# A change to a kernel

A Trainium2 kernel in raw Bass. Each change is traced through the code before it is run; then its result is given, and at the end why.

## The inputs

The reference program's inputs, by name, type and shape:

~~~text
x: float32 [8, 256, 512]
ctx_2048: float32 [8, 256, 512]
L0_xattn_ssm_kernel: float32 [32, 512]
L0_xattn_D: float32 [32]
L0_ffn_w1: float32 [2048, 512]
L0_ffn_b1: float32 [2048]
L0_ffn_w2: float32 [512, 2048]
L0_ffn_b2: float32 [512]
L1_xattn_context_lens: int32 [1]
L1_xattn_Wq: float32 [512, 512]
L1_xattn_bq: float32 [512]
L1_xattn_gq: float32 [512]
L1_xattn_Wk: float32 [512, 512]
L1_xattn_bk: float32 [512]
L1_xattn_gk: float32 [512]
L1_xattn_Wv: float32 [512, 512]
L1_xattn_bv: float32 [512]
L1_xattn_Wk_img: float32 [512, 512]
L1_xattn_bk_img: float32 [512]
L1_xattn_gk_img: float32 [512]
L1_xattn_Wv_img: float32 [512, 512]
L1_xattn_bv_img: float32 [512]
L1_xattn_Wo: float32 [512, 512]
L1_xattn_bo: float32 [512]
L1_ffn_wa: float32 [512, 16]
L1_ffn_rg: float32 [16, 512, 256]
L1_ffn_rgb: float32 [16, 256]
L1_ffn_rw1: float32 [16, 512, 256]
L1_ffn_rb1: float32 [16, 256]
L1_ffn_rw2: float32 [16, 256, 512]
L1_ffn_rb2: float32 [16, 512]
L1_ffn_sg: float32 [2, 512, 256]
L1_ffn_sgb: float32 [2, 256]
L1_ffn_sw1: float32 [2, 512, 256]
L1_ffn_sb1: float32 [2, 256]
L1_ffn_sw2: float32 [2, 256, 512]
L1_ffn_sb2: float32 [2, 512]
~~~

## The kernel

This version passes the check below. Parts that the changes do not touch are left out, as marked.

~~~python
from contextlib import ExitStack, contextmanager
import numpy as np
import concourse.bass as bass
from concourse import mybir
from concourse.alu_op_type import AluOpType as ALU
ACT = mybir.ActivationFunctionType
AX = mybir.AxisListType
F32 = mybir.dt.float32
BF16 = mybir.dt.bfloat16
I32 = mybir.dt.int32
U32 = mybir.dt.uint32
P = 128
B, S, D = 8, 256, 512
TOK = B * S
NT = TOK // P
DC = D // P
TPB = S // P
FF = 2048
FC = FF // P
# ... lines 20 to 26 left out
ROUND = 12582912.0
class Link:
    def __init__(self, engine, sem):
        self.engine, self.sem, self.start, self.n, self.i, self.per = engine, sem, 0, 0, None, 0
    def at(self):
        return self.start + self.n if self.i is None else self.i * self.per + (self.start + self.n)
    def __call__(self, instruction, wait=True):
        instruction.then_inc(self.sem, 1)
        self.n += 1
        if wait:
            self.engine.wait_ge(self.sem, self.at())
# ... lines 38 to 47 left out
class Ahead:
    def __init__(self, ctxT, raw, vbias, rows, kw, vw, source):
        self.ctxT, self.raw, self.vbias, self.rows, self.kw, self.vw, self.source = ctxT, raw, vbias, rows, kw, vw, source
class Kernel:
    def __init__(self, nc, ins, out, scratch, ctx):
        self.nc, self.ins, self.out, self.scratch = nc, ins, out, scratch
        sb = lambda name, shape, dt: ctx.enter_context(nc.sbuf_tensor(name, shape, dt))
        self.x = None
        self.ident = sb("ident", [P, P], F32)
        self.ident_b = sb("ident_b", [P, P], BF16)
        self.reverse = sb("reverse", [P, P], F32)
        self.ones = sb("ones", [P, P], F32)
        self.small = sb("small", [P, 8], F32)
        self.pow_half = sb("pow_half", [P, NT], F32)
        self.vectors = sb("vectors", [P, 24], F32)
        self.w1T = self.w2T = None
        self.last_stored = ctx.enter_context(nc.semaphore("last_keys_stored"))
        self.open_semaphores, self.semaphores = ExitStack(), []
    def semaphore(self, name):
        self.semaphores.append(self.open_semaphores.enter_context(self.nc.semaphore(name)))
        return self.semaphores[-1]
# ... lines 69 to 75 left out
PIECES = FF * D // P // PIECE
# ... lines 77 to 80 left out
def stage_transposes(k, ctxT, qT):
    nc = k.nc
    with ExitStack() as ctx:
        sb = lambda name, shape, dt: ctx.enter_context(nc.sbuf_tensor(name, shape, dt))
# ... lines 85 to 87 left out
        mean = sb("t_mean", [P, NT], F32)
# ... lines 89 to 96 left out
        sem = k.semaphore
# ... lines 98 to 118 left out
        def _(pool):
            pool.memset(k.small[:, 0:3], ROUND).then_inc(made, 1)
            pool.memset(k.small[:, 3:4], LN_EPS).then_inc(made, 1)
            pool.memset(k.small[:, 4:5], -ROUND).then_inc(made, 1)
# ... lines 123 to 168 left out
        def _(dve):
# ... lines 170 to 174 left out
            for i in range(4):
                tiles = quarter(i)
                dve.wait_ge(x_loaded[i], 16)
                for t in range(4 * i, 4 * i + 4):
                    link(dve.bn_stats(stats[:, t, :], k.x[:, t, :]), wait=False)
# ... lines 180 to 195 left out
def stage_long_conv(k, ctxT, q_and_out, tern):
# ... lines 197 to 201 left out
    with ExitStack() as ctx:
        sb = lambda name, shape, dt: ctx.enter_context(nc.sbuf_tensor(name, shape, dt))
# ... lines 204 to 212 left out
        total, sums, inv = sb("w_total", [P, 2 * PIECES], F32), sb("w_sums", [P, 2], F32), sb("w_inv", [P, 2], F32)
        sem = k.semaphore
        raw_loaded = [sem(f"w_loaded{i}") for i in range(RAW_PIECES)]
        abs_summed, inv_ready, scaled, rounded, dve_step = (sem(f"w_{n}") for n in ("abs", "inv", "scaled", "round", "dve"))
# ... lines 217 to 238 left out
        def _(act):
# ... lines 240 to 250 left out
            def scale(n):
# ... lines 252 to 254 left out
                act.activation(piece, piece, ACT.Identity, bias=k.small[:, 2:3], scale=inv[:, n // PIECES:n // PIECES + 1]).then_inc(scaled, 1)
            def sign(n):
                m = n + 2 * PIECES
                act.wait_ge(scaled, n + 1)
# ... lines 259 to 262 left out
            def repeat_k(h):
                if h >= 2:
                    act.wait_ge(kv_ready, 2 * (h - 1))
                act.activation(halves(kx[h % 2]), twice(ctxT, h), ACT.Copy).then_inc(kx_ready, 1)
            def repeat_q(h):
                if h >= 2:
                    act.wait_ge(prod_ready, 3 * (h - 1))
                act.activation(halves(qx[h % 2]), twice(q_and_out, h), ACT.Copy).then_inc(qx_ready, 1)
            def extend_y(h):
                act.wait_ge(conv_done, h + 1)
                y = blocks(Y[h % 2])
                act.activation(y[:, :, 1:, 0:WIDE - 1], y[:, :, 1:, HD0:HD0 + WIDE - 1], ACT.Copy).then_inc(y_extended, 1)
# ... lines 275 to 324 left out
        def _(dve):
            link = Link(dve, dve_step)
            def weight_scales():
                link(dve.tensor_reduce(sums[:, :], total_at(), AX.X, ALU.add))
                link(dve.tensor_scalar(k.small[:, 0:2], sums[:, :], 1.0 / (FF * D), W_EPS, ALU.mult, ALU.max))
                dve.reciprocal(inv[:, :], k.small[:, 0:2]).then_inc(inv_ready, 1)
# ... lines 331 to 371 left out
def known(n):
    return isinstance(n, int)
# ... lines 374 to 381 left out
BIAS_ROWS = 96
FIRST_TILES = slice(0, 4)
OTHER_TILES = slice(4, NT)
LOWEST = -3.4028234663852886e38
class TileScales:
    def __init__(self, stats, sb):
        self.stats = stats
        self.mean, self.quant, self.dequant, self.hi, self.lo, self.var, self.tmp, self.rstd = (
            sb(f"ffn_{n}", [P, NT], F32) for n in ("mean", "quant", "dequant", "hi", "lo", "var", "tmp", "rstd"))
    def variance(self, link, engine, tiles):
        mean, var, tmp = self.mean[:, tiles], self.var[:, tiles], self.tmp[:, tiles]
        part = lambda n: self.stats[:, tiles, n]
# ... lines 394 to 402 left out
    def offsets(self, link, engine, tiles):
        link(engine.tensor_tensor(self.hi[:, tiles], self.hi[:, tiles], self.mean[:, tiles], ALU.subtract))
        link(engine.tensor_tensor(self.lo[:, tiles], self.mean[:, tiles], self.lo[:, tiles], ALU.subtract))
    def inverse_root(self, k, pool, tiles):
        return pool.tensor_tensor(self.rstd[:, tiles], self.var[:, tiles], k.pow_half[:, tiles], ALU.pow)
    def normalised(self, link, engine, tiles):
        link(engine.tensor_tensor(self.hi[:, tiles], self.hi[:, tiles], self.rstd[:, tiles], ALU.mult))
        link(engine.tensor_tensor(self.lo[:, tiles], self.lo[:, tiles], self.rstd[:, tiles], ALU.mult))
    def quantisers(self, k, link, dve, tiles):
        link(dve.scalar_tensor_tensor(self.hi[:, tiles], self.hi[:, tiles], ACT_EPS, self.lo[:, tiles], ALU.max, ALU.max))
# ... lines 413 to 425 stand in the diff
            sem(f"e_{n}") for n in ("staged", "transposed", "added", "seen", "dve", "first"))
        b_loaded, parts_made = k.semaphore("e_bload"), k.semaphore("e_parts")
        block = ctx.enter_context(nc.Block())
        @block.sync
        def _(sp):
            for dst, name, n in ((b1, "L0_ffn_b1", FF), (b2, "L0_ffn_b2", D)):
# ... lines 432 to 434 left out
        def _(act):
            def copy_weights(n):
# ... lines 437 to 441 left out
                else:
                    dst = k.w2T[:, :].rearrange("p (c d) -> p c d", c=FC)[:, g % 2 * 8:g % 2 * 8 + 8, g // 2 * P:(g // 2 + 1) * P]
                    src = ps_n[:, :, :]
                act.activation(dst, src, ACT.Copy).then_inc(w_copied, 1)
            for t in range(NT):
                act.wait_ge(transposed, t + 1)
                act.activation(part[t % 4][:, :, :], outT[:, :, t * P:(t + 1) * P], ACT.Copy).then_inc(staged, 1)
                if t >= 2:
# ... lines 450 to 459 stand in the diff
            parts(pool.tensor_copy(b1_parts[middle, :], b1[middle, :]))
            parts(pool.tensor_copy(b1_parts[low, :], b1[low, :]))
            parts(pool.tensor_tensor(b1[low, :], b1[low, :], b1_parts[low, :], ALU.subtract))
            parts(pool.tensor_copy(b1_parts[low, :], b1[low, :]))
            pool.wait_ge(added, FIRST_TILES.stop + 4)
            pool.wait_ge(seen, 2 * FIRST_TILES.stop)
            scales.variance(parts, pool, FIRST_TILES)
            parts(scales.inverse_root(k, pool, FIRST_TILES))
# ... lines 468 to 473 stand in the diff
            def turn_weights(n):
                g = n % PIECES
                if n >= 3:
                    pe.wait_ge(w_copied, n - 2)
                for j in range(8):
                    c, a = (j // 2, j % 2) if n < PIECES else (j, 0)
                    col = g * PIECE + (a * D + c * P if n < PIECES else c * P)
                    last = pe.transpose(ps_w[n % 3][:, j, :], tern[n // PIECES][:, col:col + P], k.ident_b[:, :])
                last.then_inc(w_turned, 1)
            for t in range(NT):
                pe.wait_ge(staged, t + 1)
                pe.wait_ge(added, t + 1)
                for c in range(DC):
# ... lines 487 to 492 stand in the diff
            dve.sem_inc(added, 4)
            for t in range(NT):
                dve.wait_ge(transposed, t + 5)
                dve.tensor_tensor_reduce(k.x[:, t, :], k.x[:, t, :], ps[t % 4][:, :], 1.0, LOWEST, ALU.add, ALU.max,
                                         scales.hi[:, t:t + 1]).then_inc(added, 1)
# ... lines 498 to 521 stand in the diff
        warm = sb("f_warm", [P, 1], F32)
        d_raw = [sb(f"f_draw{i}", [P, F2 * D], F32) for i in range(2)]
        d_parts = [sb(f"f_dparts{i}", [P, 2, F2 * D], BF16) for i in range(2)]
        col = lambda p, c: sc[p][:, c:c + 1]
        psT = ctx.enter_context(nc.psum_tensor("ps_fT", [P, DC, P], BF16))
        psH = ctx.enter_context(nc.psum_tensor("ps_fH", [P, DC, 512], F32))
        psQ = [ctx.enter_context(nc.psum_tensor(f"ps_fQ{i}", [P, 8, P], BF16)) for i in range(2)]
# ... lines 529 to 538 stand in the diff
        rows_zeroed, ahead_loaded, ahead_high = (sem(n) for n in ("rz", "ahl", "ahh"))
        first_batch = ahead.ctxT[:, :, 0:S]
        half = lambda side: slice(side * (D // 2), (side + 1) * (D // 2))
        block = ctx.enter_context(nc.Block())
        tile = lambda t: k.x[:, bass.ds(t, 1), :]
        one = lambda a, t: a[:, bass.ds(t, 1)]
        mean, quant, dequant = scales.mean, scales.quant, scales.dequant
        others_var, others_rstd = sem("ov"), sem("ors")
        GROUPS = (FIRST_TILES, OTHER_TILES)
        runs = lambda j: not known(j) or 0 <= j < NT
        later = lambda j: not known(j) or j >= 2
        def steps(engine, step, link=None, per=0):
# ... lines 551 to 559 left out
        def _(sp):
# ... lines 561 to 565 left out
            def load_ahead():
                for raw, name in zip(ahead.raw, ("L1_xattn_Wk_img", "L1_xattn_Wv_img")):
                    sp.dma_start(raw, k.ins[name].rearrange("(c p) n -> p c n", p=P)).then_inc(ahead_loaded, 16)
                sp.dma_start(ahead.vbias[:, :], broadcast_rows(k.ins["L1_xattn_bv_img"], D)).then_inc(ahead_loaded, 16)
                rows = ahead.rows
                sp.wait_ge(rows_zeroed, 1)
                for place, name in (("bk", "L1_xattn_bk_img"), ("gk", "L1_xattn_gk_img"), ("bq", "L1_xattn_bq"), ("gq", "L1_xattn_gq")):
                    sp.dma_start(rows[ROWS[place]:ROWS[place] + DC, :], k.ins[name].rearrange("(c p) -> c p", p=P)).then_inc(ahead_loaded, 16)
                for place, name in (("sgb", "L1_ffn_sgb"), ("sb1", "L1_ffn_sb1")):
                    for e in range(2):
                        row = ROWS[place] + 2 * e
                        sp.dma_start(rows[row:row + 2, :], k.ins[name][e, :].rearrange("(c p) -> c p", p=P)).then_inc(ahead_loaded, 16)
# ... lines 578 to 586 left out
                sp.wait_ge(d_stored[i], 16 * E_N // 2)
            sp.wait_ge(ahead_loaded, 16 * 11)
        @block.vector
        def _(dve):
            link = Link(dve, dve_step)
# ... lines 592 to 599 stand in the diff
                scales.offsets(link, dve, OTHER_TILES)
            def other_quantisers():
# ... lines 602 to 620 stand in the diff
            def centre(t, p):
                dve.wait_ge(gelu_done, t + 1)
                link(dve.tensor_scalar(col(p, NEG_MEAN), col(p, SUM), -1.0 / FF, None, ALU.mult))
                dve.tensor_scalar(h[p][:, :], h[p][:, :], col(p, NEG_MEAN), None, ALU.add).then_inc(centred, 1)
            def farthest(t, p):
                dve.wait_ge(centred, t + 1)
                link(dve.tensor_reduce(col(p, AMAX), h[p][:, :], AX.X, ALU.max, apply_absolute_value=True), wait=False)
            def scale_of(t, p):
# ... lines 629 to 633 left out
                link(dve.tensor_scalar(one(out_scale, t), col(p, AMAX), 1.0 / 127.0, k.small[:, 1:2], ALU.mult, ALU.mult), wait=False)
            def round_h(t, p):
                dve.wait_ge(h_scaled, t + 1)
                dve.tensor_scalar(qb[p][:, :], h[p][:, :], ROUND, None, ALU.subtract).then_inc(qb_ready, 1)
            def add_y(t, p):
# ... lines 639 to 642 left out
                dve.scalar_tensor_tensor(tile(t), psY[:, :].unsqueeze(1), one(out_scale, t), tile(t), ALU.mult, ALU.add)\
                   .then_inc(y_added, 1)
            def low_of_batch():
                dve.wait_ge(ahead_high, 1)
                dve.tensor_tensor(ahead.source[1][:, :, :], first_batch, ahead.source[0][:, :, :], ALU.subtract)
            def low_of_keys(side):
                dve.wait_ge(ahead_high, 2 + side)
                dve.tensor_tensor(ahead.kw[:, 1, :, half(side)], ahead.raw[0][:, :, half(side)], ahead.kw[:, 0, :, half(side)],
                                  ALU.subtract)
            def low_of_values():
# ... lines 653 to 666 stand in the diff
                    low_of_batch()
                    low_of_keys(0)
                if known(n) and n == NT + 1:
                    low_of_keys(1)
                    low_of_values()
                if runs(n - 2):
                    add_y(n - 2, p)
                if runs(n):
                    round_h(n, p)
                if runs(n + 1):
# ... lines 677 to 683 left out
        def _(act):
            def copy_qaT(t, p):
                act.wait_ge(qaT_psum, t + 1)
                act.activation(qaT[p][:, :, :], psT[:, :, :], ACT.Copy).then_inc(qaT_ready, 1)
            def copy_inverse(group, pieces):
                act.wait_ge(parts_psum, group + 1)
                for first, last in pieces:
                    act.activation(inverse_rows[0:BIAS_ROWS, first:last, :],
                                   psQ[first // 8][0:BIAS_ROWS, first % 8:first % 8 + last - first, :], ACT.Copy).then_inc(rows_ready, 1)
            def gelu(t, p):
                act.wait_ge(h_psum, t + 1)
                if later(t):
                    act.wait_ge(qb_ready, t - 1)
                act.activation(h[p][:, :], psH[:, :, :].rearrange("p f n -> p (f n)"), ACT.Gelu, scale=one(dequant, t),
                               accum_out=col(p, SUM)).then_inc(gelu_done, 1)
# ... lines 699 to 705 left out
            def copy_qbT(t, p):
                act.wait_ge(qbT_psum, t * 2 + 1)
                act.activation(qbT[p][:, 0:8, :], psQ[0][:, :, :], ACT.Copy).then_inc(qbT_ready[0], 1)
# ... lines 709 to 712 left out
            def step(n, p):
                if runs(n + 1):
                    gelu(n + 1, 1 - p)
                if runs(n):
                    scale(n, p)
                if runs(n + 1):
                    square(n + 1, 1 - p)
                if runs(n):
# ... lines 721 to 730 stand in the diff
            act.wait_ge(ahead_loaded, 16 * 11)
            for side in range(2):
                act.activation(ahead.kw[:, 0, :, half(side)], ahead.raw[0][:, :, half(side)], ACT.Copy).then_inc(ahead_high, 1)
# ... lines 734 to 740 stand in the diff
                pool.tensor_tensor(tile(t), tile(t), b2[:, :].unsqueeze(1), ALU.add).then_inc(biased, 1)
            def inverse_root(t):
                pool.wait_ge(var_ready, t + 1)
                pool.tensor_tensor(col(t % 2, RSTD), col(t % 2, VAR), k.pow_half[:, 0:1], ALU.pow).then_inc(rstd_ready, 1)
# ... lines 745 to 754 left out
            scales.inverse_root(k, pool, OTHER_TILES).then_inc(others_rstd, 1)
# ... lines 756 to 765 left out
        def _(pe):
            def transpose_qa(t, p):
                pe.wait_ge(qa_ready, t + 1)
                if not known(t) or t:
                    pe.wait_ge(qaT_ready, t)
                for c in range(DC):
                    last = pe.transpose(psT[:, c, :], qa[p][:, c * P:(c + 1) * P], k.ident_b[:, :])
                last.then_inc(qaT_psum, 1)
            def turn_inverse(group):
                pe.wait_ge(parts_ready, group + 1)
                tiles = GROUPS[group]
                for t in range(tiles.start, tiles.stop):
                    last = pe.transpose(psQ[t // 8][0:BIAS_ROWS, t % 8, :], inverse_parts[:, t, :], k.ident_b[:, :])
                last.then_inc(parts_psum, 1)
            def up(t, p):
                pe.wait_ge(qaT_ready, t + 1)
# ... lines 782 to 788 stand in the diff
                                  start=(c == 0), stop=False)
                if known(t) and t < 2:
                    pe.wait_ge(rows_ready, 1 + 2 * t)
                for f in range(DC):
                    last = pe.matmul(psH[:, f, :], inverse_rows[0:BIAS_ROWS, bass.ds(t, 1), :].rearrange("p o t -> p (o t)"),
                                     b1_parts[0:BIAS_ROWS, f * 512:(f + 1) * 512], start=False, stop=True)
                last.then_inc(h_psum, 1)
# ... lines 796 to 803 left out
            def down(t, p):
                if not known(t) or t:
                    pe.wait_ge(y_added, t)
                for c in range(FC):
                    if c % 8 == 0:
                        pe.wait_ge(qbT_ready[c // 8], t + 1)
                    last = pe.matmul(psY[:, :], qbT[p][:, c, :], k.w2T[:, c * D:(c + 1) * D],
                                     start=(c == 0), stop=(c == FC - 1))
                last.then_inc(y_psum, 1)
            def step(n, p):
                if runs(n + 1):
# ... lines 815 to 821 stand in the diff
            steps(pe, step)
RMS_EPS = 1e-6
HEADS, HD = 16, 32
HC = P // HD
# ... lines 826 to 834 left out
        instruction = pe.matmul(out, stationary[a], moving[b], start=first and n == 0, stop=last and n == 2)
# ... lines 836 to 846 left out
        last = pe.matmul(out[:, t:t + 1], folded[:, t * P:(t + 1) * P], k.ones[:, 0:1], start=True, stop=True)
# ... lines 848 to 854 left out
        last = dve.tensor_scalar(diag[:, t, :], k.ident[:, :], r[:, t:t + 1], None, ALU.mult)
    return last
def stage_keys_values(k, ahead, qw, ow, vectors, ks, v_hi, v_lo, x_mean, x_rstd, qs, kb, k_hi, k_lo):
    nc = k.nc
    with ExitStack() as ctx:
        sb = lambda name, shape, dt: ctx.enter_context(nc.sbuf_tensor(name, shape, dt))
        parts = lambda name: tuple(sb(f"kv_{name}{h}", [P, DC, S], BF16) for h in ("hi", "lo"))
        key_sources = [ahead.source, parts("c1"), parts("c2")]
        query_source = parts("cq")
        ctxT, kw, vw, raw, rows, vbias = ahead.ctxT, ahead.kw, ahead.vw, ahead.raw, ahead.rows, ahead.vbias
# ... lines 865 to 877 left out
        sem = lambda name: k.semaphore(("k_" + name))
        c_high, c_low, k_psum, v_psum, squared, sum_psum, var_ready, r_ready, diag_ready, r_psum = (
            sem(n) for n in ("ch", "cl", "kp", "vp", "sq", "sp", "vr", "rr", "di", "rp"))
# ... lines 881 to 921 left out
        def _(sp):
            def store(i):
# ... lines 924 to 926 left out
                for j, part in enumerate((k_hi[p], k_lo[p], k_hi[p])):
                    target = ks[b:b + 1, j * HD:(j + 1) * HD, :, :, :].rearrange("o d h c s -> (o h) d (c s)")
                    sp.dma_start(target, part[:, :, :].rearrange("p c s -> p (c s)")).then_inc(done, 16)
            def stack(i):
                p = i % 2
                for j, (part, ready) in enumerate(((k_hi[p], k_high), (k_hi[p], k_high), (k_lo[p], k_low))):
                    sp.wait_ge(ready, i + 1)
                    for h in range(HC):
                        sp.dma_start(qs[batch(i)][j * HD:(j + 1) * HD, h, :, :], part[h * HD:(h + 1) * HD, :, :]).then_inc(q_stacked, 16)
# ... lines 936 to 951 left out
        def _(act):
            def split_source(i):
                hi = source(i)[0]
                if is_key(i):
                    if batch(i) >= 3:
                        act.wait_ge(v_psum, 2 * (batch(i) - 2))
                    act.activation(hi[:, :, :], ctxT[:, :, at(batch(i))], ACT.Copy).then_inc(c_high, 1)
                else:
                    if batch(i):
                        act.wait_ge(k_psum, 2 * (ITEMS.index(("q", batch(i) - 1)) + 1))
                    for t in range(TPB):
                        act.wait_ge(xt_psum, batch(i) * TPB + t + 1)
                        act.activation(hi[:, :, t * P:(t + 1) * P], psX[t][:, :].rearrange("p (c t) -> p c t", c=DC),
                                       ACT.Copy).then_inc(c_high, 1)
# ... lines 966 to 977 left out
            def values_high(b, t):
                act.wait_ge(v_full, b * 2 + (t + 1))
                act.activation(vtile(v_hi, b, t), heads(vf[t][:, :]), ACT.Copy).then_inc(v_high, 1)
            def high(i, p):
# ... lines 982 to 987 left out
                act.activation(k_hi[p][:, :, :], u[p][:, :, :], ACT.Copy).then_inc(k_high, 1)
            def split_weights(n):
                act.wait_ge(w_loaded[n], 16)
                act.activation(late[n][1][:, 0, :, :], late[n][2], ACT.Copy).then_inc(w_high, 1)
# ... lines 992 to 1007 left out
        def _(dve):
# ... lines 1009 to 1039 left out
            def low(i, p):
# ... lines 1041 to 1061 left out
            dve.tensor_copy(vectors[:, :], psW[:, 0:vectors.shape[1]]).then_inc(vectors_ready, 1)
# ... lines 1063 to 1103 left out
        def _(pe):
# ... lines 1105 to 1146 left out
            pe.transpose(psW[:, :], rows[:, :], k.ident[:, :]).then_inc(rows_turned, 1)
# ... lines 1148 to 1160 left out
def stage_attention(k, ks, v_hi, v_lo, qw, ow, vectors, x_mean, x_rstd, stats, qs, kb, ahead):
    nc = k.nc
    with ExitStack() as ctx:
        sb = lambda name, shape, dt: ctx.enter_context(nc.sbuf_tensor(name, shape, dt))
# ... lines 1165 to 1190 left out
        sem = lambda name: k.semaphore(("at_" + name))
# ... lines 1192 to 1196 left out
        sum_psum, var_ready, r_ready, diag_ready, r_psum = (sem(n) for n in ("sup", "var", "rr", "di", "rp"))
# ... lines 1198 to 1215 left out
        def _(sp):
# ... lines 1217 to 1220 left out
            for b, u in STEPS:
# ... lines 1222 to 1229 left out
                if u == 2 and queried(q):
                    sp.wait_ge(st_psum, (q - 1) * G)
                    for j, part in enumerate((q_hi, q_hi, q_lo)):
                        if j != 1:
                            sp.wait_ge((q_high, q_low)[j // 2], nth(q) + 1)
                        for h in range(HC):
                            sp.dma_start(qs[q % 2][j * HD:(j + 1) * HD, h, :, :], part[h * HD:(h + 1) * HD, :, :]).then_inc(stacked, 16)
# ... lines 1237 to 1555 left out
SETS = 4
# ... lines 1557 to 1567 left out
def stage_router(k, stats, xaff, sgu, sd, down_bias, kept):
    nc = k.nc
    with ExitStack() as ctx:
        sb = lambda name, shape, dt: ctx.enter_context(nc.sbuf_tensor(name, shape, dt))
        two = lambda name, shape, dt: [sb(f"{name}{i}", shape, dt) for i in range(2)]
        wa = sb("r_wa", [P, DC, E_N], F32)
        mean, var, tmp, rstd, gain, shift = (sb(f"r_{n}", [P, NT], F32) for n in ("mean", "var", "tmp", "rstd", "gain", "shift"))
        xn, xT = two("r_xn", [P, D], F32), two("r_xT", [P, DC, P], F32)
        rows = [sb(f"r_rows{i}", [P, 2, D], BF16) for i in range(SETS)]
# ... lines 1577 to 1586 left out
        sem = lambda name: k.semaphore(("r_" + name))
        wa_loaded, dve_step, var_ready, rstd_ready, xn_ready, added, x_psum, xT_ready, x_high, x_low, logits, exped = (
            sem(n) for n in ("wa", "dve", "var", "rstd", "xn", "add", "xp", "xT", "xh", "xl", "log", "ex"))
        bias_zeroed, bias_loaded, bias_high, x_stored, scaled = (sem(n) for n in ("bz", "bl", "bh", "xst", "sca"))
# ... lines 1591 to 1630 left out
        def _(dve):
# ... lines 1632 to 1634 left out
            def scales(n, tiles):
# ... lines 1636 to 1712 left out
def stage_route_and_shared(k, xaff, sgu, sd, down_bias, xT, W, bias_rows, expert, token, target, weight, e_rows, e_yo, fetched, late_shares):
    nc = k.nc
    with ExitStack() as ctx:
        sb = lambda name, shape, dt: ctx.enter_context(nc.sbuf_tensor(name, shape, dt))
# ... lines 1717 to 1732 left out
        both = table_of()
        before = sb("s_before", [P, P], F32)
# ... lines 1735 to 1779 left out
        sem = lambda name: k.semaphore(("s_" + name))
        consts, both_ready, counted, dve_step, slots_ready, scattered = (sem(n) for n in ("co", "bo", "ct", "dve", "sl", "sc"))
        gu_psum, gelu_done, y_full, y_high, y_low, d_psum, d_added = (
# ... lines 1783 to 2004 left out
        def _(act):
            def load_xT(i):
                act.dma_start(xT[i % 2][:, :, :, :].rearrange("p s h d -> p s (h d)"), turned_dram[EARLY[i], :, :, :]).then_inc(xT_loaded[i % 2], 16)
            def keep_shares():
                act.wait_ge(cols_turned, 2)
                act.activation(sharesT[0:K_ROWS, 0:NT // 2, :], turned_shares(0)[0:K_ROWS, :, :], ACT.Copy).then_inc(shares_ready, 1)
                act.activation(late_shares[0:K_ROWS, :, :], turned_shares(1)[0:K_ROWS, 0:2 * ST, :], ACT.Copy).then_inc(shares_ready, 1)
                act.activation(sharesT[0:K_ROWS, NT // 2:, :], turned_shares(1)[0:K_ROWS, 2 * ST:, :], ACT.Copy).then_inc(shares_ready, 1)
            act.activation(warm[:, :], k.small[:, 2:3], ACT.Gelu)
            def raw_highs(n):
# ... lines 2015 to 2017 left out
                act.activation(W_half(n, 0), raw_at(n), ACT.Copy).then_inc(raw_high, 1)
            for i in range(CN):
                halves = range(2 * FIRST_E[i], 2 * FIRST_E[i + 1])
                quarter = lambda n: halves[len(halves) * n // 4:len(halves) * (n + 1) // 4]
                for e in range(SH_N):
# ... lines 2023 to 2028 left out
                    last.then_inc(gelu_done, 1)
# ... lines 2030 to 2038 left out
                    act.activation(y_hi[:, e, :, :], gf[e][:, :, :], ACT.Copy).then_inc(y_high, 1)
# ... lines 2040 to 2096 left out
def stage_experts(k, out, sgu, sd, down_bias, shares, late_xT, late_loaded, W, bias_rows, expert, token, target, weight, rows, yo, fetched, stored):
    nc = k.nc
    with ExitStack() as ctx:
        sb = lambda name, shape, dt: ctx.enter_context(nc.sbuf_tensor(name, shape, dt))
        two = lambda name, shape, dt: [sb(f"{name}{i}", shape, dt) for i in range(2)]
        parts = [a[:, :] for a in two("e_parts", [P, 2 * F2 * D], BF16)]
# ... lines 2103 to 2113 left out
        sem = lambda name: k.semaphore(("e_" + name))
        rows_loaded, x_stored, _ = fetched
        parts_loaded = [sem(f"wl{i}") for i in range(2)]
        x_psum, x_high, x_low, g_psum, u_psum, gelu_done, y_full, y_high, y_low, d_psum, out_ready, w1_ready = (
# ... lines 2118 to 2140 left out
        part = lambda j, h: parts[j % 2].rearrange("p (h c d) -> p h c d", h=2, c=F2)[:, h, :, :]
# ... lines 2142 to 2159 left out
        def _(sp):
            for j in range(NBLK):
# ... lines 2162 to 2164 left out
                sp.dma_start(parts[j % 2], expert_down_parts(k)[bass.ds(e, 1), :, :].rearrange("o p n -> (o p) n")).then_inc(parts_loaded[j % 2], 16)
# ... lines 2166 to 2182 left out
        def _(act):
            def out_rows(j):
# ... lines 2185 to 2189 left out
                act.activation(yo[j % 2], psD[j % 2][:, :], ACT.Copy, scale=weight[:, j:j + 1]).then_inc(out_ready, 1)
            def gelu(j):
# ... lines 2192 to 2198 left out
                last.then_inc(gelu_done, 1)
            def x_split(j):
# ... lines 2201 to 2203 left out
                act.activation(xT[j % 2][:, 0, :, :], psX[0][:, :, :], ACT.Copy).then_inc(x_high, 1)
            def y_split(j):
# ... lines 2206 to 2208 left out
                act.activation(y_hi[j % 2][:, :, :], y[j % 2][:, :, :], ACT.Copy).then_inc(y_high, 1)
# ... lines 2210 to 2219 left out
            for i in range(len(LATE)):
                for e in range(SH_N):
# ... lines 2222 to 2231 left out
                    act.activation(late_hi[:, e, :, :], gf[e], ACT.Copy).then_inc(late_high, 1)
        @block.vector
        def _(dve):
# ... lines 2235 to 2245 left out
            def gate(j):
                dve.wait_ge(gelu_done, j + 1)
# ... lines 2248 to 2405 left out
def build(nc, ins, out, scratch):
    with ExitStack() as ctx:
        k = Kernel(nc, ins, out, scratch, ctx)
        left = lambda stack, name, shape, dt: stack.enter_context(nc.sbuf_tensor(name, shape, dt))
# ... lines 2410 to 2412 left out
        scales = TileScales(stats, lambda name, shape, dt: left(ctx, name, shape, dt))
        with ExitStack() as attention:
            with ExitStack() as context:
                ctxT = context.enter_context(nc.sbuf_tensor("ctxT", [P, DC, TOK], F32, side="right"))
                with ExitStack() as low:
                    with ExitStack() as conv:
                        outT = left(conv, "outT", [P, DC, TOK], F32)
                        tern = [left(conv, f"w_tern{i}", [P, FF * D // P], BF16) for i in range(2)]
                        stage_transposes(k, ctxT, outT)
                        stage_long_conv(k, ctxT, outT, tern)
# ... lines 2423 to 2436 stand in the diff
                v_lo = left(attention, "v_lo", [P, NT, HEADS, VC], BF16)
                qw, ow = (left(attention, n, [P, 2, DC, D], BF16) for n in ("qw", "ow"))
                x_mean, x_rstd = (left(attention, n, [P, NT], F32) for n in ("x_mean", "x_rstd"))
                kb = left(attention, "kb0", [P, HC, DC, S], BF16)
                k_hi, k_lo = ([left(attention, f"kv_{n}{i}", [P, DC, S], BF16) for i in range(2)] for n in ("khi", "klo"))
                stage_keys_values(k, ahead, qw, ow, k.vectors, ks, v_hi, v_lo, x_mean, x_rstd, qs, kb, k_hi, k_lo)
                k.retired_stack.close()
            k.retire_semaphores()
            stage_attention(k, ks, v_hi, v_lo, qw, ow, k.vectors, x_mean, x_rstd, stats, qs, kb, ahead)
            k.retired_stack.close()
        with ExitStack() as moe:
# ... lines 2448 to 2457 left out
            lasting = lambda name: moe.enter_context(nc.semaphore(name))
# ... lines 2459 to 2476 left out
def program(nc, ins, out):
    scratch = {"taps": nc.dram_tensor("taps_padded", [H0, PAD + D], F32, kind="Internal").ap(),
               "keys": nc.dram_tensor("keys_stacked", [B, STACK, HC, DC, S], BF16, kind="Internal").ap(),
               "rows": nc.dram_tensor("token_rows", [TOK, 2 * D], BF16, kind="Internal").ap(),
               "turned": nc.dram_tensor("turned_tiles", [NT, P, 2 * DC * P], BF16, kind="Internal").ap(),
               "mid": nc.dram_tensor("mid_rows", [TOK, D], F32, kind="Internal").ap(),
               "down": nc.dram_tensor("down_parts", [E_N, P * 2 * F2 * D], BF16, kind="Internal").ap(),
               "slots": nc.dram_tensor("slot_table", [NBLK * BLK, 2], F32, kind="Internal").ap(),
               "results": nc.dram_tensor("expert_results", [2 * TOK + NBLK * BLK, D], F32, kind="Internal").ap()}
# ... lines 2486 to 2491 left out
def kernel(**inputs):
# ... lines 2493 to 2496 left out
    for name in INPUTS:
        a = np.ascontiguousarray(inputs[name])
        arrays[f"in_{name}"] = a
        ins[name] = nc.dram_tensor(f"in_{name}", a.shape, mybir.dt.from_np(a.dtype), kind="ExternalInput").ap()
# ... lines 2501 to 2503 left out
~~~

## The check

Each version is built for the chip and then run in the instruction-level simulator with its race detector on. The run must end, and the outputs must be finite and agree with the reference within bounds. A version can fail by a data race, a semaphore race, a deadlock, NaN or inf, wrong values, a read of memory that it has not written, or a refusal by the build. The simulator fills memory that was never written with NaN and refuses most reads of bytes that still belong to an earlier tile.

## Change 1, to the kernel above

~~~diff
--- before.py
+++ after.py
@@ -413,13 +413,42 @@
         link(dve.reciprocal(self.tmp[:, tiles], self.hi[:, tiles]))
         link(dve.scalar_tensor_tensor(self.quant[:, tiles], self.tmp[:, tiles], 127.0, self.rstd[:, tiles], ALU.mult, ALU.mult))
         link(dve.tensor_scalar(self.dequant[:, tiles], self.hi[:, tiles], 1.0 / 127.0, k.small[:, 0:1], ALU.mult, ALU.mult))
-def stage_ffn_entry(k, outT, tern, scales, b1, b1_parts, b2):
+class Quantised:
+    def __init__(self, k, sb):
+        self.scaled, self.qa, self.qaT = sb("f_scaled0", [P, D], F32), sb("f_qa0", [P, D], BF16), sb("f_qaT0", [P, DC, P], BF16)
+        self.inverse, self.rows = sb("f_inverse", [P, NT], F32), sb("f_inverse_rows", [P, NT, P], BF16)
+        self.qbT = sb("f_qbT1", [P, FC, P], BF16)
+        self.parts = self.qbT[:, :, 0:BIAS_ROWS]
+        sem = lambda name: k.semaphore("f_" + name)
+        self.qa_ready, self.qaT_psum, self.qaT_ready = (sem(n) for n in ("qa", "qaTp", "qaT"))
+        self.parts_zeroed, self.inverted, self.parts_ready, self.parts_psum, self.rows_ready = (
+            sem(n) for n in ("pz", "inv", "pr", "pp", "rr"))
+    def round_tile(self, link, dve, scaled, qa, tile, mean, quant):
+        link(dve.tensor_scalar(scaled, tile, mean, quant, ALU.subtract, ALU.mult))
+        dve.tensor_scalar(qa, scaled, ROUND, ROUND, ALU.add, ALU.subtract).then_inc(self.qa_ready, 1)
+    def invert(self, dve, dequant, tiles):
+        return dve.reciprocal(self.inverse[:, tiles], dequant[:, tiles])
+    def split_inverse(self, link, engine, tiles):
+        engine.wait_ge(self.parts_zeroed, 1)
+        part = lambda n: self.parts[:, tiles, n]
+        whole = self.inverse[:, tiles]
+        link(engine.tensor_copy(part(0), whole))
+        link(engine.tensor_copy(part(32), whole), wait=False)
+        link(engine.tensor_copy(part(64), whole), wait=False)
+        link(engine.tensor_tensor(whole, whole, part(0), ALU.subtract))
+        link(engine.tensor_copy(part(1), whole))
+        link(engine.tensor_copy(part(33), whole), wait=False)
+        link(engine.tensor_tensor(whole, whole, part(1), ALU.subtract))
+        engine.tensor_copy(part(2), whole).then_inc(self.parts_ready, 1)
+FIRST_AFTER = 11
+def stage_ffn_entry(k, outT, tern, scales, b1, b1_parts, b2, quantised):
     nc = k.nc
     with ExitStack() as ctx:
         sb = lambda name, shape, dt: ctx.enter_context(nc.sbuf_tensor(name, shape, dt))
         part = [sb(f"e_part{i}", [P, DC, P], F32) for i in range(4)]
         ps = [ctx.enter_context(nc.psum_tensor(f"ps_e{i}", [P, D], F32)) for i in range(4)]
         ps_w = [ctx.enter_context(nc.psum_tensor(f"ps_ew{i}", [P, 8, P], BF16)) for i in range(3)]
+        ps_first = ctx.enter_context(nc.psum_tensor("ps_ef", [P, 2 * DC, P], BF16))
         w_turned, w_copied = k.semaphore("e_wt"), k.semaphore("e_wc")
         sem = k.semaphore
         staged, transposed, added, seen, dve_step, first_ready = (
@@ -450,10 +479,15 @@
                     copy_weights(t - 2)
             for n in range(NT - 2, NT):
                 copy_weights(n)
+            act.wait_ge(quantised.parts_psum, 1)
+            act.activation(quantised.rows[0:BIAS_ROWS, FIRST_TILES, :], ps_first[0:BIAS_ROWS, DC:, :], ACT.Copy).then_inc(quantised.rows_ready, 1)
+            act.wait_ge(quantised.qaT_psum, 1)
+            act.activation(quantised.qaT[:, :, :], ps_first[:, 0:DC, :], ACT.Copy).then_inc(quantised.qaT_ready, 1)
         @block.gpsimd
         def _(pool):
             parts = Link(pool, parts_made)
             middle, low = slice(32, 64), slice(64, 96)
+            pool.memset(quantised.parts, 0.0).then_inc(quantised.parts_zeroed, 1)
             pool.wait_ge(b_loaded, 32)
             parts(pool.tensor_copy(b1_parts[:, :], b1[:, :]))
             parts(pool.tensor_tensor(b1[:, :], b1[:, :], b1_parts[:, :], ALU.subtract))
@@ -468,6 +502,8 @@
             scales.offsets(parts, pool, FIRST_TILES)
             scales.normalised(parts, pool, FIRST_TILES)
             pool.sem_inc(first_ready, 1)
+            pool.wait_ge(quantised.inverted, 1)
+            quantised.split_inverse(parts, pool, FIRST_TILES)
         @block.tensor
         def _(pe):
             pe.sem_inc(transposed, 4)
@@ -487,6 +523,15 @@
                     last = pe.matmul(ps[t % 4][:, c * P:(c + 1) * P], part[t % 4][:, c, :], k.reverse[:, :], start=True, stop=True)
                 last.then_inc(transposed, 1)
                 turn_weights(t)
+            pe.wait_ge(quantised.parts_ready, 1)
+            for t in range(FIRST_TILES.start, FIRST_TILES.stop):
+                last = pe.transpose(ps_first[0:BIAS_ROWS, DC + t, :], quantised.parts[:, t, :], k.ident_b[:, :])
+            last.then_inc(quantised.parts_psum, 1)
+            pe.wait_ge(quantised.qa_ready, 1)
+            pe.wait_ge(quantised.rows_ready, 1)
+            for c in range(DC):
+                last = pe.transpose(ps_first[:, c, :], quantised.qa[:, c * P:(c + 1) * P], k.ident_b[:, :])
+            last.then_inc(quantised.qaT_psum, 1)
         @block.vector
         def _(dve):
             link = Link(dve, dve_step)
@@ -498,24 +543,26 @@
                 dve.wait_ge(added, t + 5)
                 dve.bn_stats(scales.stats[:, t, :], k.x[:, t, :]).then_inc(seen, 1)
                 dve.tensor_reduce(scales.lo[:, t:t + 1], k.x[:, t, :], AX.X, ALU.min).then_inc(seen, 1)
-            dve.wait_ge(first_ready, 1)
-            scales.quantisers(k, link, dve, FIRST_TILES)
+                if t == FIRST_AFTER:
+                    dve.wait_ge(first_ready, 1)
+                    scales.quantisers(k, link, dve, FIRST_TILES)
+                    quantised.invert(dve, scales.dequant, FIRST_TILES).then_inc(quantised.inverted, 1)
+                    quantised.round_tile(link, dve, quantised.scaled[:, :], quantised.qa[:, :], k.x[:, 0, :],
+                                         scales.mean[:, 0:1], scales.quant[:, 0:1])
 def expert_down_parts(k):
     return k.scratch["down"].rearrange("e (p n) -> e p n", p=P)
-def stage_ffn(k, scales, b1_parts, b2, ahead):
+def stage_ffn(k, scales, b1_parts, b2, ahead, quantised):
     nc = k.nc
     with ExitStack() as ctx:
         sb = lambda name, shape, dt: ctx.enter_context(nc.sbuf_tensor(name, shape, dt))
-        scaled = [sb(f"f_scaled{i}", [P, D], F32) for i in range(2)]
-        qa = [sb(f"f_qa{i}", [P, D], BF16) for i in range(2)]
-        qaT = [sb(f"f_qaT{i}", [P, DC, P], BF16) for i in range(2)]
+        scaled = [quantised.scaled, sb("f_scaled1", [P, D], F32)]
+        qa = [quantised.qa, sb("f_qa1", [P, D], BF16)]
+        qaT = [quantised.qaT, sb("f_qaT1", [P, DC, P], BF16)]
         h = [sb(f"f_h{i}", [P, FF], F32) for i in range(2)]
         qb = [sb(f"f_qb{i}", [P, FF], BF16) for i in range(2)]
-        qbT = [sb(f"f_qbT{i}", [P, FC, P], BF16) for i in range(2)]
+        qbT = [sb("f_qbT0", [P, FC, P], BF16), quantised.qbT]
         squares = sb("f_squares", [P, FF], BF16)
-        inverse = sb("f_inverse", [P, NT], F32)
-        inverse_parts = qbT[1][:, :, 0:BIAS_ROWS]
-        inverse_rows = sb("f_inverse_rows", [P, NT, P], BF16)
+        inverse_parts, inverse_rows = quantised.parts, quantised.rows
         SUM, SQUARE_SUM, NEG_MEAN, VAR, RSTD, AMAX, INV, QUANT = range(8)
         sc = [sb(f"f_sc{i}", [P, 8], F32) for i in range(2)]
         out_scale = sb("f_out_scale", [P, NT], F32)
@@ -529,10 +576,11 @@
         psY = ctx.enter_context(nc.psum_tensor("ps_fY", [P, D], F32))
         sem = lambda name: k.semaphore(("f_" + name))
         dve_step, squared, var_ready = (sem(n) for n in ("dve", "sq", "var"))
-        qa_ready, qaT_psum, qaT_ready, h_psum, gelu_done = (sem(n) for n in ("qa", "qaTp", "qaT", "hp", "gelu"))
+        qa_ready, qaT_psum, qaT_ready = quantised.qa_ready, quantised.qaT_psum, quantised.qaT_ready
+        h_psum, gelu_done = sem("hp"), sem("gelu")
         rstd_ready, centred, quant_ready, h_scaled, qb_ready = (sem(n) for n in ("rstd", "cent", "quant", "hsc", "qb"))
         qbT_psum, y_psum, y_added, biased = (sem(n) for n in ("qbTp", "yp", "ya", "biased"))
-        parts_zeroed, parts_ready, parts_psum, rows_ready = (sem(n) for n in ("pz", "pr", "pp", "rr"))
+        parts_ready, parts_psum, rows_ready = quantised.parts_ready, quantised.parts_psum, quantised.rows_ready
         qbT_ready = [sem("qbT0"), sem("qbT1")]
         d_loaded, d_stored = ([sem(f"{n}{i}") for i in range(2)] for n in ("dl", "ds"))
         d_high, d_low = sem("dh"), sem("dlow")
@@ -592,8 +640,7 @@
             def quantise_x(t, p):
                 if later(t):
                     dve.wait_ge(qaT_psum, t - 1)
-                link(dve.tensor_scalar(scaled[p][:, :], tile(t), one(mean, t), one(quant, t), ALU.subtract, ALU.mult))
-                dve.tensor_scalar(qa[p][:, :], scaled[p][:, :], ROUND, ROUND, ALU.add, ALU.subtract).then_inc(qa_ready, 1)
+                quantised.round_tile(link, dve, scaled[p][:, :], qa[p][:, :], tile(t), one(mean, t), one(quant, t))
             def other_variances():
                 scales.variance(link, dve, OTHER_TILES)
                 dve.sem_inc(others_var, 1)
@@ -602,19 +649,6 @@
                 dve.wait_ge(others_rstd, 1)
                 scales.normalised(link, dve, OTHER_TILES)
                 scales.quantisers(k, link, dve, OTHER_TILES)
-            def split_inverse(tiles):
-                dve.wait_ge(parts_zeroed, 1)
-                part = lambda n: inverse_parts[:, tiles, n]
-                whole = inverse[:, tiles]
-                link(dve.reciprocal(whole, dequant[:, tiles]))
-                link(dve.tensor_copy(part(0), whole))
-                link(dve.tensor_copy(part(32), whole), wait=False)
-                link(dve.tensor_copy(part(64), whole), wait=False)
-                link(dve.tensor_tensor(whole, whole, part(0), ALU.subtract))
-                link(dve.tensor_copy(part(1), whole))
-                link(dve.tensor_copy(part(33), whole), wait=False)
-                link(dve.tensor_tensor(whole, whole, part(1), ALU.subtract))
-                dve.tensor_copy(part(2), whole).then_inc(parts_ready, 1)
             def copy_qbT(t, p):
                 dve.wait_ge(qbT_psum, t * 2 + 2)
                 dve.tensor_copy(qbT[p][:, 8:, :], psQ[1][:, :, :]).then_inc(qbT_ready[1], 1)
@@ -653,14 +687,14 @@
                 dve.wait_ge(ahead_high, 4)
                 dve.tensor_tensor(ahead.vw[:, 1, :, :], ahead.raw[1], ahead.vw[:, 0, :, :], ALU.subtract)
             def step(n, p):
-                if runs(n + 3):
+                if runs(n + 3) and not (known(n) and n == -3):
                     quantise_x(n + 3, 1 - p)
-                if known(n) and n == -3:
-                    split_inverse(FIRST_TILES)
+                if known(n) and n == -2:
                     other_variances()
                 if known(n) and n == -1:
                     other_quantisers()
-                    split_inverse(OTHER_TILES)
+                    link(quantised.invert(dve, dequant, OTHER_TILES))
+                    quantised.split_inverse(link, dve, OTHER_TILES)
                 if runs(n + 1):
                     centre(n + 1, 1 - p)
                 if known(n) and n == NT:
@@ -721,10 +755,8 @@
                     copy_qbT(n, p)
                 if known(n) and n == -1:
                     copy_inverse(1, ((4, 8), (8, NT)))
-                if runs(n + 3):
+                if runs(n + 3) and not (known(n) and n == -3):
                     copy_qaT(n + 3, 1 - p)
-                if known(n) and n == -3:
-                    copy_inverse(0, ((0, 4),))
             act.activation(warm[:, :], k.small[:, 1:2], ACT.Gelu)
             steps(act, step)
             act.activation(ahead.source[0][:, :, :], first_batch, ACT.Copy).then_inc(ahead_high, 1)
@@ -734,7 +766,6 @@
             act.activation(ahead.vw[:, 0, :, :], ahead.raw[1], ACT.Copy).then_inc(ahead_high, 1)
         @block.gpsimd
         def _(pool):
-            pool.memset(inverse_parts[:, :, :], 0.0).then_inc(parts_zeroed, 1)
             pool.memset(ahead.rows[:, :], 0.0).then_inc(rows_zeroed, 1)
             def add_bias2(t, p):
                 pool.wait_ge(qa_ready, t + 1)
@@ -782,7 +813,7 @@
                 if not known(t) or t:
                     pe.wait_ge(gelu_done, t)
                 for f in range(DC):
-                    if known(t) and t < 2 and f == DC - 1:
+                    if known(t) and t == 1 and f == DC - 1:
                         turn_inverse(t)
                     for c in range(DC):
                         pe.matmul(psH[:, f, :], qaT[p][:, c, :], k.w1T[:, c * FF + f * 512:c * FF + (f + 1) * 512],
@@ -815,7 +846,7 @@
                     up(n + 1, 1 - p)
                 if runs(n - 1):
                     transpose_qb(n - 1, 1 - p)
-                if runs(n + 2):
+                if runs(n + 2) and not (known(n) and n == -2):
                     transpose_qa(n + 2, p)
                 if runs(n - 2):
                     down(n - 2, p)
@@ -2423,14 +2454,15 @@
                         k.w1T, k.w2T = (low.enter_context(nc.sbuf_tensor(n, [P, FF * D // P], BF16, side="right")) for n in ("w1T", "w2T"))
                         b2 = low.enter_context(nc.sbuf_tensor("ffn_b2", [P, D], F32, side="right"))
                         b1_parts = low.enter_context(nc.sbuf_tensor("ffn_b1_parts", [P, FF], BF16, side="right"))
+                        quantised = Quantised(k, lambda name, shape, dt: low.enter_context(nc.sbuf_tensor(name, shape, dt, side="right")))
                         b1 = conv.enter_context(nc.sbuf_tensor("ffn_b1", [P, FF], F32, side="right"))
-                        stage_ffn_entry(k, outT, tern, scales, b1, b1_parts, b2)
+                        stage_ffn_entry(k, outT, tern, scales, b1, b1_parts, b2, quantised)
                     qs = [left(attention, f"qs{i}", [P, HC, DC, S], BF16) for i in range(2)]
                     kw, vw = (left(attention, n, [P, 2, DC, D], BF16) for n in ("kw", "vw"))
                     ahead = Ahead(ctxT, [a[:, :, :, :].bitcast(F32).rearrange("p h c s -> p h (c s)") for a in qs],
                                   left(attention, "kv_vbias", [P, D], F32), left(attention, "kv_rows", [P, P], F32), kw, vw,
                                   tuple(left(attention, f"kv_c0{h}", [P, DC, S], BF16) for h in ("hi", "lo")))
-                    stage_ffn(k, scales, b1_parts, b2, ahead)
+                    stage_ffn(k, scales, b1_parts, b2, ahead, quantised)
                 k.retire_semaphores()
                 ks = scratch["keys"]
                 v_hi = left(attention, "v_hi", [P, NT, HEADS, VC], BF16)
~~~

### Trace

1. The diff, hunk by hunk.
- New class `Quantised` holds `f_scaled0`, `f_qa0`, `f_qaT0`, `f_inverse`, `f_inverse_rows`, `f_qbT1`, eight semaphores, and the helpers `round_tile`, `invert`, `split_inverse`.
- `stage_ffn_entry` gains PSUM `ps_first`.
- Entry ACT: two closing copies. Entry Pool: a memset and `split_inverse(FIRST_TILES)`. Entry PE: four parts transposes and four `qa` transposes.
- Entry DVE: quantisers move from after the loop to `t == FIRST_AFTER` (11), with `invert` and tile 0's rounding added.
- `stage_ffn`: buffers and semaphores taken from `quantised`; its own `split_inverse` and Pool memset go; tile 0 is skipped in quantise, transpose and copy; `other_variances` moves from n=-3 to n=-2; `turn_inverse` runs for group 1 only.
- `build`: `Quantised` goes on the right side under `low`, before `b1`.

2. PSUM in the entry. `ps` is 4 x 512 x 4 B, four banks. `ps_w` is 3 x 8 x 128 x 2 B, three banks. `ps_first` is 2*DC x 128 x 2 = 2048 B, one bank. The total is exactly eight banks, and the bank belongs to no other tensor of the stage.

3. SBUF. `Quantised` adds 2048+1024+1024+64+4096+4096 = 12352 B per partition. The printed entry residents are `ctxT` 32 KiB, weights 32, `b2` 2, `b1_parts` 4, `b1` 8, `outT` 32, `tern` 32, `part` 8 and `x` 32 (allocated in unprinted lines), about 182 KiB. Small tables add a few KiB, so roughly 197 KiB stands against the usable 208 the Trainium skill gives. In `stage_ffn` the same buffers only change owner. `b1` is entered last on the right and released with `conv`, before `low`, so the right stack unwinds in order.

4. Can entry DVE at t=11 wait for something behind it? It waits `first_ready`. Pool needs `added >= FIRST_TILES.stop + 4` = 8 and `seen >= 8`. `added` starts at 4 and reaches 8 at t=3; `seen` gets two per tile, 8 after t=3. Besides those Pool needs only `b_loaded` 32 from the sync queue. So `first_ready` comes without DVE's later trips. At t=0 and t=5 the branch is not taken; at t=15 only the ordinary work runs.

5. DVE data at t=11. `quantisers` ends with `link(... self.dequant ...)`, which waits, so `invert` reads finished `dequant[:,0:4]`. `quant` was linked earlier; `mean` was finished by Pool's linked `variance` before `first_ready`. Tile 0 of `k.x` was awaited through `added >= 5`. `round_tile` links `scaled` before the second `tensor_scalar`. Trips 12 to 15 write `scales.hi`/`lo` columns 12 and up, disjoint from 0:4.

6. Pool `split_inverse`. `wait_ge(inverted, 1)` covers `whole`; `wait_ge(parts_zeroed, 1)` covers its own memset. `part(0)` is linked before `whole - part(0)`. Are the unwaited copies to `part(32)` and `part(64)` a hazard? They read `whole`, which the next subtraction overwrites in place. The Trainium skill warns that Pool cores are unsynchronised, but its hazard is reading partitions that another core wrote. Here every operand spans the same 128 partitions, so core k handles partitions 16k to 16k+15 in each instruction and starts the next only after its share of the last. The read precedes the overwrite per core. How the detector models this form on Pool is not visible in the printed lines.

7. Does `parts_ready` = 1 cover all pieces? Each waiting link waits for the whole count of `parts_made`. The last subtraction's wait includes copies 0, 32, 64, 1 and 33, and the final copy to `part(2)` carries `parts_ready` itself. Yes. Operands are SBUF only, legal for Pool; the fp32 minus bf16 form has the `b1`/`b1_parts` shape.

8. Entry tail. PE after t=15 waits `parts_ready` 1, transposes `[128,96]` into `ps_first[0:96, 4..7, :]`, and raises `parts_psum`. ACT, after `copy_weights(15)`, copies to `rows[0:96, 0:4, :]`, shape [96,4,128] on both sides, and raises `rows_ready`. PE waits `qa_ready` 1 and `rows_ready` 1 before it writes columns 0..3 of the same bank; ACT waits `qaT_psum` 1 before reading. PE and ACT therefore never use the bank together. The chain DVE, Pool, PE, ACT, PE, ACT has no return edge.

9. `stage_ffn` counts on entry: `qa_ready`, `qaT_psum`, `qaT_ready`, `parts_ready`, `parts_psum`, `rows_ready` all 1. No retire call stands between the two stages in `build`. n=-2 (p=0): `quantise_x(1, 1)` makes `qa_ready` 2. n=-1: `quantise_x(2, 0)` waits `qaT_psum >= 1`, already met, so `qa[0]` is free. PE n=-1: `up(0)` waits `qaT_ready` 1 and `rows_ready` 1, both met; `transpose_qa(1)` waits `qa_ready` 2. ACT `copy_qaT(1)` at n=-2 waits `qaT_psum` 2.

10. Group 1. DVE n=-1 raises `parts_ready` to 2. PE n=0, `up(1)`, calls `turn_inverse(1)`, which waits 2 and gives `parts_psum` 2. ACT n=-1 runs `gelu(0)`, then `copy_inverse(1, ...)` for two increments, `rows_ready` 3; `up(1)` waits `1 + 2*1` = 3. `up(1)` itself needs `qaT_ready` 2, which ACT gave at n=-2. No cycle.

11. `parts_ready` is raised by Pool, then by DVE. Can a wait meet the wrong one? PE's entry wait for 1 precedes the entry's end, and DVE's increment lies in the next block after its own link chain, so the two are separated, assuming a block ends with all engines joined. The other shared semaphores keep one incrementing engine.

12. Moved `other_variances` still raises `others_var` before `other_quantisers` at n=-1 waits `others_rstd`; Pool's inverse root needs only that signal in the printed lines. The DVE prologue loses nine linked instructions (one quantise, eight split). `Link.at` uses `start + n`; how `steps` sets `start` is left out, so this rests unseen. Per-trip links of the steady loop do not change: `round_tile` keeps one.

13. Dangling names: `parts_zeroed` and `inverse` are no longer used in `stage_ffn`; `inverse_parts`, `inverse_rows` and `dequant` are bound. `qbT[1]` still aliases the parts, and PE turns group 1 in `up(1)` before tile 1's `copy_qbT`.

14. Weighing: no fault follows from the printed lines. The riskiest new access is the shared bank `ps_first`, closed by `pe.wait_ge(quantised.rows_ready, 1)`. The remaining doubts are the unwaited Pool copies and the hidden `steps`. The forecast is a pass.

Verdict before the run: it passes the check (chance of passing: 82 in 100).

### Result

The version passed the check. It also gave the right result on a Trainium2 chip.

## Why change 1 passed

A near version failed with a data race:

~~~text
PsumBankConflict: PSUM bank conflict (core 0): PE WRITE(ps_ef) and the earlier Activation READ(ps_ef) both use PSUM bank 7, partitions 0-31, and nothing orders them: the earlier instruction is Activation instruction #241 and engine PE is only synchronized with Activation instructions through #237.
Prior Instruction I-2007 : ACT Activation wait:S[f_pp]>=1 out=[dt.bfloat16@f_inverse_rows_set:[[2048, 96], [1, 512]]] in=[dt.bfloat16@ps_ef_set+512:[[1024, 96], [1, 512]], 0, 1, 0] func=ActivationFunctionType.Copy  update:S[f_rr]++1
[cut]
~~~

From that version to this one (the hunks that bear on the fault; 4 others are left out):

~~~diff
--- before.py
+++ after.py
@@ -525,4 +529,5 @@
             last.then_inc(quantised.parts_psum, 1)
             pe.wait_ge(quantised.qa_ready, 1)
+            pe.wait_ge(quantised.rows_ready, 1)
             for c in range(DC):
                 last = pe.transpose(ps_first[:, c, :], quantised.qa[:, c * P:(c + 1) * P], k.ident_b[:, :])
~~~

The easiest place to break is `ps_first`: 2*DC x 128 bf16 values, 2048 B, fill one PSUM bank with two unrelated results. The inverse parts go to `ps_first[0:BIAS_ROWS, DC + t, :]` and tile 0's transposed `qa` to `ps_first[:, c, :]`. ACT's copy of the first half-result reads columns 4 to 7 while PE could already write columns 0 to 3. The columns are disjoint, but the rule is by bank and 32-partition quadrant. The message says so for "PSUM bank 7, partitions 0-31", and the PSUM page says that disjoint columns still collide.

`pe.wait_ge(quantised.rows_ready, 1)` keeps it right: ACT's copy carries `.then_inc(quantised.rows_ready, 1)`, so PE starts the `qa` transposes after the read. The near version had only `pe.wait_ge(quantised.qa_ready, 1)`, which DVE raises and which says nothing about ACT. Its message names that copy, by `f_inverse_rows_set` as output, `ps_ef_set+512` as input and `S[f_rr]++1`, and says PE was synchronized only through Activation #237 while the read is #241. The PE instruction is cut from the message; it is likely one of the four `qa` transposes. The other way round, ACT's second copy waits `qaT_psum` 1. Moving the split to Pool does not itself order these two.

The trace in hindsight. Step 8 decided it, with step 2: it names the shared bank and the wait that separates the two uses. The recounts hold: 4 + 3 + 1 banks, 12352 B, nine links removed from the prologue, `rows_ready` 3 for tile 1. Step 5's "linked `variance`" rests on a body partly left out, step 11 on an assumed join at the block's end, step 12 on the hidden `steps`. The simulator pass shows that the checker accepts the unwaited Pool copies of step 6 and the `steps` counts of step 12; the separate chip run gave the right result, though one run does not prove every timing.

To carry over. When two results are packed into one PSUM bank, check that the PE write of the second waits for the other engine's read of the first, even at disjoint columns, because the conflict is by bank and 32-partition quadrant.
